# Rework of the group-norm statistics prologue: statistics shared between the vector and scalar engines, weights loaded earlier, weight-split schedule moved, and the first two matmul jobs reordered

A Trainium2 kernel in raw Bass, reviewed for correctness before it was run.

## The reference

~~~python
import numpy as np
import jax
import jax.numpy as jnp
def _softmax(x, axis=-1):
    return jax.nn.softmax(x, axis=axis)
def _gelu(x):
    return jax.nn.gelu(x, approximate=True)
def _silu(x):
    return jax.nn.silu(x)
def _sigmoid(x):
    return jax.nn.sigmoid(x)
def _layernorm(x, axis=-1, eps=1e-05):
    m = jnp.mean(x, axis=axis, keepdims=True)
    v = jnp.var(x, axis=axis, keepdims=True)
    return (x - m) / jnp.sqrt(v + eps)
def _scatter_add(tgt, idx, src, axis=0):
    return tgt.at[idx].add(src)
def _segment_sum(src, seg, n):
    return jax.ops.segment_sum(src, seg, n)
kernel_name = 'mk_conv_preact_d1_conv_nchw2048_r2_a66e94'
def setup_inputs(seed: int=0):
    np.random.seed(seed)
    _w = jnp.asarray
    def _rec_inputs():
        import jax
        import jax.numpy as jnp
        _gk = jax.random.key(seed)
        x = -9.26e-05 + 0.9999 * jax.random.normal(jax.random.fold_in(_gk, 1), (4, 1024, 48, 48), jnp.float32)
        return x
    x = _rec_inputs()
    def _L0_conv_setup():
        import jax, jax.numpy as jnp
        import numpy as np
        N, C, H, WD = (4, 1024, 48, 48)
        KH = 9
        key = jax.random.key(seed)
        k1, k2, k3 = jax.random.split(key, 3)
        fea = jax.random.normal(k1, (N, C, H, WD), dtype=jnp.float32)
        W = jax.random.normal(k2, (C, C, KH, 1), dtype=jnp.float32) * 0.01
        b = jax.random.normal(k3, (C,), dtype=jnp.float32) * 0.01
        return {'fea': fea, 'W': W, 'b': b}
    _L0_conv_all = _L0_conv_setup()
    _L0_conv_in = {k: v for k, v in _L0_conv_all.items() if k in ('W', 'b')}
    del _L0_conv_all
    return {'x': x, 'L0_conv_W': _L0_conv_in['W'], 'L0_conv_b': _L0_conv_in['b']}
def reference(x, L0_conv_W, L0_conv_b):
    import jax
    import jax.numpy as jnp
    def _L0_conv_ref(fea, W, b):
        import jax, jax.numpy as jnp
        import numpy as np
        N, C, H, WD = (4, 1024, 48, 48)
        KH = 9
        kh = W.shape[2]
        Wm = W[:, :, (kh - 1) // 2, 0]
        bb = b[None, :, None]
        def step(carry, x):
            new = jax.nn.relu(jnp.einsum('oc,ncw->now', Wm, carry) + bb) + x
            return (new, new)
        xs = jnp.moveaxis(fea, 2, 0)
        _, ys = jax.lax.scan(step, xs[0], xs[1:])
        down = jnp.concatenate([xs[:1], ys], axis=0)
        _, ys2 = jax.lax.scan(step, down[-1], down[:-1], reverse=True)
        stack = jnp.concatenate([ys2, down[-1:]], axis=0)
        return jnp.moveaxis(stack, 0, 2)
    def _gn(v, G=32, eps=1e-05):
        B_, C_, H_, W_ = v.shape
        g = v.reshape(B_, G, C_ // G, H_, W_)
        m = jnp.mean(g, axis=(2, 3, 4), keepdims=True)
        s = jnp.var(g, axis=(2, 3, 4), keepdims=True)
        return ((g - m) / jnp.sqrt(s + eps)).reshape(v.shape)
    def _ln_c(v, eps=1e-06):
        m = jnp.mean(v, axis=1, keepdims=True)
        s = jnp.var(v, axis=1, keepdims=True)
        return (v - m) / jnp.sqrt(s + eps)
    def _ln_t(v, eps=1e-05):
        m = jnp.mean(v, axis=-1, keepdims=True)
        s = jnp.var(v, axis=-1, keepdims=True)
        return (v - m) / jnp.sqrt(s + eps)
    def _to_tokens(v):
        B_, C_, H_, W_ = v.shape
        return v.reshape(B_, C_, H_ * W_).transpose(0, 2, 1)
    def _from_tokens(t, like):
        B_, C_, H_, W_ = like.shape
        return t.transpose(0, 2, 1).reshape(B_, C_, H_, W_)
    x = x + _L0_conv_ref(_gn(x), L0_conv_W, L0_conv_b)
    return x
_drawn_inputs = setup_inputs
def setup_inputs(seed=0):
    import zlib
    import numpy as np
    out = dict(_drawn_inputs(seed))
    spreads = {}
    factors = {'L0_conv_b': 8.0}
    for name, (base, spread) in spreads.items():
        noise = np.random.default_rng([zlib.crc32(name.encode()), seed]).standard_normal(out[name].shape)
        drawn = base * np.exp(spread * noise) if base else spread * noise
        out[name] = jnp.asarray(drawn.astype(out[name].dtype))
    for name, factor in factors.items():
        out[name] = (out[name] * factor).astype(out[name].dtype)
    return out
~~~

## The kernel before

This version passed the check below.

~~~python
from contextlib import ExitStack
import numpy as np
import concourse.bass as bass
from concourse import mybir
from concourse.alu_op_type import AluOpType as ALU
F32 = mybir.dt.float32
F32R = mybir.dt.float32r
ACT = mybir.ActivationFunctionType
P = 128
K = 8
KB = 4
C = 1024
H = 48
NI = 4
WIDTH = 48
COLS = NI * WIDTH
CHUNKS = 3
W16 = WIDTH // CHUNKS
Q = 64
HALF = 512
B32 = 32
QUADS = 4
GN_GROUP = 32
GN_EPS = 1e-5
BN_DIM = 6
RING = 8
GROUPS = H // RING
LAST = GROUPS - 1
STAT_CHUNKS = 4
TC = K // STAT_CHUNKS
ROWS = H - 1
STEPS = CHUNKS * ROWS * 2
DOWN = CHUNKS * ROWS
JOBS = STEPS + 1
XN_SLOTS = 4
ACT_QUADS = 2
BANKS = 8
W_TILES = 16
W_POOL = 13
LAST_PIECES = ((0, 2), (2, 4))
XN_AHEAD = 2
SLOTS = 6
def row_of(i):
    step = i // CHUNKS
    return step + 1 if step < ROWS else 2 * ROWS - 1 - step
def blocks_of(j):
    return ((j + 1) % 2, j % 2)
def first_done(i):
    return 2 * i + 1
def second_done(i):
    return 2 * i + 2
def members(j):
    return [i for i in (j - 1, j) if 0 <= i < STEPS]
def build(nc, x_rows, w_t, bias, down_rows, out_rows):
    with ExitStack() as ctx:
        def sb(name, shape, dt=F32):
            return ctx.enter_context(nc.sbuf_tensor(name, shape, dt))
        def sem(name):
            return ctx.enter_context(nc.semaphore(name))
        w_hi = sb("w_hi", [P, K, C], F32R)
        w_lo = sb("w_lo", [P, K, C], F32R)
        st_hi = sb("st_hi", [P, K, (SLOTS + 1) * Q], F32R)
        st_lo = sb("st_lo", [P, K, (SLOTS + 1) * Q], F32R)
        x_ring = sb("x_ring", [P, RING, K * COLS])
        d_ring = sb("d_ring", [P, RING, K * COLS])
        xn = sb("xn", [P, XN_SLOTS, K * Q])
        turn = sb("turn", [P, 3 * HALF])
        bias_sb = sb("bias_sb", [P, K])
        group_avg = sb("group_avg", [P, P])
        moments = sb("moments", [P, K * NI, 2])
        delta = sb("delta", [P, K * NI])
        spread = sb("spread", [P, K * NI])
        gn_mean = sb("gn_mean", [P, K * NI])
        gn_var = sb("gn_var", [P, K * NI])
        gn_root = sb("gn_root", [P, K * NI])
        gn_std = sb("gn_std", [P, K * NI])
        gn_rstd = sb("gn_rstd", [P, K * NI])
        eps = sb("eps", [P, 1])
        table_probe = sb("table_probe", [P, 1])
        bank = [ctx.enter_context(nc.psum_tensor(f"bank{b}", [P, HALF], F32)) for b in range(BANKS)]
        blocks = turn[:, 0:ACT_QUADS * P]
        channels = [turn[:, (1 + t) * HALF:(2 + t) * HALF].rearrange("p (k c) -> p k c", k=KB) for t in range(2)]
        bn = turn[:, 0:K * NI * GROUPS * BN_DIM].rearrange("p (c s) -> p c s", c=K * NI)
        raw_area = d_ring[:, 1:RING, :].rearrange("p r e -> p (r e)")
        w_raw = [raw_area[:, t * HALF:(t + 1) * HALF] for t in range(W_TILES)]
        def w_place(t):
            o, n = divmod(t, K)
            return o, KB * blocks_of(o)[n // KB] + n % KB
        def w_order(o, k):
            b = blocks_of(o).index(k // KB)
            return K * o + KB * b + k % KB
        def w_cols(w, o, k):
            return w[:, k, o * HALF:(o + 1) * HALF]
        def stat_cols(ring, i):
            return ring[:, :, i * WIDTH:(i + 1) * WIDTH]
        def x_chunk(h, c, k0=0, k1=K):
            row = x_ring[:, h % RING, :].rearrange("p (k n w) -> p k n w", k=K, n=NI)
            return row[:, k0:k1, :, c * W16:(c + 1) * W16]
        def d_chunk(h, c, k0=0, k1=K):
            row = d_ring[:, h % RING, :].rearrange("p (k c e) -> p k c e", k=K, c=CHUNKS)
            return row[:, k0:k1, c, :]
        def xn_chunk(i, k0=0, k1=K):
            return xn[:, i % XN_SLOTS, :].rearrange("p (k e) -> p k e", k=K)[:, k0:k1, :]
        def by_image(ap):
            return ap.rearrange("p k (n w) -> p k n w", n=NI)
        def table(t, k0=0, k1=K):
            v = t[:, :].rearrange("p (k n) -> p k n", k=K)[:, k0:k1, :]
            return v.unsqueeze(3).broadcast_to([P, k1 - k0, NI, W16])
        def places(i):
            return (SLOTS, 0) if i % SLOTS == 0 else (i % SLOTS,)
        def slot(st, at, k0, k1):
            return st[:, k0:k1, at * Q:(at + 1) * Q]
        def stationary(st, j, k):
            i = members(j)[0]
            at = places(i)[-1]
            return st[:, k, at * Q:at * Q + used(j)]
        def source(t, q, u):
            return t[q * B32:(q + 1) * B32, u * P:(u + 1) * P].rearrange("p (k a) -> p k a", k=KB)
        def target(j, q, u):
            return channels[j % 2][u * B32:(u + 1) * B32, :, q * B32:(q + 1) * B32]
        def used(j):
            return Q * len(members(j))
        def product_of(j, i):
            half = members(j).index(i)
            return channels[j % 2][:, :, half * Q:(half + 1) * Q]
        stat_loaded = [[sem(f"stat_loaded{a}_{c}") for c in range(STAT_CHUNKS)] for a in range(2)]
        last_loaded = [sem(f"last_loaded{k}") for k in range(K)]
        bias_loaded = sem("bias_loaded")
        w_loaded = [sem(f"w_loaded{t}") for t in range(W_TILES)]
        w_hi_ready = sem("w_hi_ready")
        w_lo_ready = sem("w_lo_ready")
        w_lo_rest_ready = sem("w_lo_rest_ready")
        stats_done = sem("stats_done")
        const_ready = sem("const_ready")
        bn_step = sem("bn_step")
        moments_ready = sem("moments_ready")
        mean_summed = sem("mean_summed")
        spread_ready = sem("spread_ready")
        var_summed = sem("var_summed")
        std_ready = sem("std_ready")
        gn_ready = sem("gn_ready")
        first_centred = sem("first_centred")
        first_row = sem("first_row")
        first_hi = sem("first_hi")
        first_lo = sem("first_lo")
        x_loaded = [sem(f"x_loaded{j}") for j in range(RING)]
        d_loaded = [sem(f"d_loaded{j}") for j in range(RING)]
        d_stored = [sem(f"d_stored{j}") for j in range(RING)]
        out_stored = [sem(f"out_stored{j}") for j in range(RING)]
        centred = sem("centred")
        xn_ready = sem("xn_ready")
        acc_ready = sem("acc_ready")
        blocks_ready = sem("blocks_ready")
        blocks_moved = sem("blocks_moved")
        direct_done = sem("direct_done")
        rectified = sem("rectified")
        y_ready = sem("y_ready")
        hi_ready = sem("hi_ready")
        lo_ready = sem("lo_ready")
        out_ready = sem("out_ready")
        last_made = sem("last_made")
        last_out = sem("last_out")
        block = ctx.enter_context(nc.Block())
        @block.sync
        def _(sp):
            for g in range(LAST):
                area = g % 2
                ring = (d_ring, x_ring)[area]
                h0 = H - RING * (g + 1)
                for c in range(STAT_CHUNKS):
                    if g >= 2:
                        sp.wait_ge(stats_done, (g - 2) * STAT_CHUNKS + c + 1)
                    cols = slice(c * TC * COLS, (c + 1) * TC * COLS)
                    sp.dma_start(ring[:, :, cols],
                                 x_rows[h0:h0 + RING, :, cols].rearrange("h p e -> p h e")
                                 ).then_inc(stat_loaded[area][c], 16)
            for k in range(K):
                if k % TC == 0:
                    sp.wait_ge(stats_done, (LAST - 2) * STAT_CHUNKS + k // TC + 1)
                cols = slice(k * COLS, (k + 1) * COLS)
                sp.dma_start(x_ring[:, :, cols], x_rows[0:RING, :, cols].rearrange("h p e -> p h e")
                             ).then_inc(last_loaded[k], 16)
            sp.wait_ge(stats_done, LAST * STAT_CHUNKS)
            for t in range(W_TILES):
                o, k = w_place(t)
                sp.dma_start(w_raw[t], w_t[k, :, o * HALF:(o + 1) * HALF]
                             ).then_inc(w_loaded[t], 16)
            sp.wait_ge(first_row, 4)
            sp.dma_start(down_rows[0, :, :], d_ring[:, 0, :]).then_inc(d_stored[0], 16)
            sp.dma_start(x_ring[:, 0, :], x_rows[RING, :, :]).then_inc(x_loaded[0], 16)
            for h in range(1, H - RING):
                sp.wait_ge(y_ready, second_done(CHUNKS * h - 1))
                sp.dma_start(down_rows[h, :, :], d_ring[:, h % RING, :]).then_inc(d_stored[h % RING], 16)
                sp.dma_start(x_ring[:, h % RING, :], x_rows[h + RING, :, :]).then_inc(x_loaded[h % RING], 16)
            for h in reversed(range(1, H)):
                sp.wait_ge(out_ready, CHUNKS * (H - h))
                sp.dma_start(out_rows[h, :, :], x_ring[:, h % RING, :]).then_inc(out_stored[h % RING], 16)
                if h >= RING:
                    sp.wait_ge(d_stored[h % RING], 16 * LAST)
                    sp.dma_start(d_ring[:, h % RING, :], down_rows[h - RING, :, :]).then_inc(d_loaded[h % RING], 16)
                above = h + 1
                if RING <= above < H:
                    sp.wait_ge(out_stored[above % RING], 16 * ((H - 1 - above) // RING + 1))
                    sp.dma_start(x_ring[:, above % RING, :], x_rows[above - RING, :, :]
                                 ).then_inc(x_loaded[above % RING], 16)
            upper = slice(KB * COLS, K * COLS)
            sp.wait_ge(out_ready, CHUNKS * H)
            sp.dma_start(out_rows[0, :, upper], x_ring[:, 0, upper]).then_inc(out_stored[0], 16)
            for n, (k0, k1) in enumerate(LAST_PIECES):
                cols = slice(k0 * COLS, k1 * COLS)
                sp.wait_ge(last_out, n + 1)
                sp.dma_start(out_rows[0, :, cols], x_ring[:, 0, cols]).then_inc(out_stored[0], 16)
            for r in range(RING):
                sp.wait_ge(out_stored[r], 16 * (GROUPS if r else GROUPS + len(LAST_PIECES)))
        @block.gpsimd
        def _(pool):
            for t in range(W_POOL):
                o, k = w_place(t)
                pool.wait_ge(w_hi_ready, t + 1)
                pool.tensor_tensor(w_cols(w_lo, o, k), w_raw[t], w_cols(w_hi, o, k).bitcast(F32),
                                   ALU.subtract).then_inc(w_lo_ready, 1)
            pool.wait_ge(gn_ready, 1)
            def normalise(i):
                h, c = row_of(i), i % CHUNKS
                if h >= RING:
                    pool.wait_ge(x_loaded[h % RING], 16 * (h // RING))
                if i >= XN_SLOTS:
                    pool.wait_ge(y_ready, second_done(i - XN_SLOTS))
                dst = by_image(xn_chunk(i))
                pool.tensor_tensor(dst, x_chunk(h, c), table(gn_mean), ALU.subtract).then_inc(centred, 1)
                pool.wait_ge(centred, i + 1)
                pool.tensor_tensor(dst, dst, table(gn_rstd), ALU.mult).then_inc(xn_ready, 1)
            def output(i):
                h, c = row_of(i), i % CHUNKS
                if h < H - RING:
                    pool.wait_ge(x_loaded[h % RING], 16 * (LAST + (H - 1 - h) // RING))
                if i == STEPS - 1:
                    pool.wait_ge(y_ready, first_done(i))
                    pool.tensor_tensor(x_chunk(h, c, KB, K), x_chunk(h, c, KB, K), by_image(d_chunk(h, c, KB, K)),
                                       ALU.add).then_inc(out_ready, 1)
                    return
                if i >= STEPS - CHUNKS:
                    pool.wait_ge(y_ready, second_done(i))
                pool.tensor_tensor(x_chunk(h, c), x_chunk(h, c), by_image(d_chunk(h, c)), ALU.add).then_inc(out_ready, 1)
            def split_lo(j, i):
                b = j % 2
                pool.wait_ge(hi_ready, first_done(i) if i == j else second_done(i))
                for at in places(i + CHUNKS):
                    final = pool.tensor_tensor(slot(st_lo, at, b * KB, (b + 1) * KB),
                                               d_chunk(row_of(i), i % CHUNKS, b * KB, (b + 1) * KB),
                                               slot(st_hi, at, b * KB, (b + 1) * KB).bitcast(F32), ALU.subtract)
                final.then_inc(lo_ready, 1)
            for i in range(XN_AHEAD):
                normalise(i)
            for j in range(JOBS):
                for i in members(j):
                    if i < STEPS - CHUNKS:
                        split_lo(j, i)
                if j + XN_AHEAD < DOWN:
                    normalise(j + XN_AHEAD)
                if DOWN - CHUNKS <= j - 1 < STEPS - 1:
                    output(j - 1)
            output(STEPS - 1)
        @block.scalar
        def _(act):
            act.dma_start(bias_sb[:, :], bias).then_inc(bias_loaded, 16)
            def w_round(t):
                o, k = w_place(t)
                act.wait_ge(w_loaded[t], 16)
                act.activation(w_cols(w_hi, o, k), w_raw[t], ACT.Copy).then_inc(w_hi_ready, 1)
            def first_split(n, c, k0, k1):
                act.wait_ge(first_row, n + 1)
                act.activation(slot(st_hi, c, k0, k1), d_chunk(0, c, k0, k1), ACT.Copy).then_inc(first_hi, 1)
            act.wait_ge(const_ready, 1)
            act.activation(table_probe[:, :], eps[:, 0:1], ACT.Sqrt)
            for t in range(3):
                w_round(t)
            act.wait_ge(var_summed, 1)
            act.activation(gn_std[:, :], bank[7][:, 0:K * NI], ACT.Sqrt, bias=eps[:, 0:1]).then_inc(std_ready, 1)
            for t in range(3, K):
                w_round(t)
            first_split(0, 0, KB, K)
            first_split(1, 0, 0, KB)
            for t in range(K, K + 3):
                w_round(t)
            first_split(2, 1, 0, K)
            for t in range(K + 3, W_TILES):
                w_round(t)
            first_split(3, 2, 0, K)
            act.wait_ge(bias_loaded, 16)
            def move_blocks(j):
                act.wait_ge(blocks_ready, j + 1)
                for u in range(ACT_QUADS):
                    for q in range(used(j) // B32):
                        final = act.activation(target(j, q, u), source(blocks, q, u), ACT.Copy)
                final.then_inc(blocks_moved, 1)
            def rectify(j):
                act.wait_ge(blocks_moved, j + 1)
                act.wait_ge(direct_done, j + 1)
                for kk in range(KB):
                    k = (j % 2) * KB + kk
                    cols = channels[j % 2][:, kk, 0:used(j)]
                    final = act.activation(cols, cols, ACT.Relu, bias=bias_sb[:, k:k + 1])
                    if j == JOBS - 1 and kk + 1 == LAST_PIECES[0][1]:
                        final.then_inc(rectified, 1)
                final.then_inc(rectified, 1)
            def split_hi(j, i):
                b = j % 2
                act.wait_ge(y_ready, first_done(i) if i == j else second_done(i))
                for at in places(i + CHUNKS):
                    final = act.activation(slot(st_hi, at, b * KB, (b + 1) * KB),
                                           d_chunk(row_of(i), i % CHUNKS, b * KB, (b + 1) * KB), ACT.Copy)
                final.then_inc(hi_ready, 1)
            for j in range(JOBS):
                move_blocks(j)
                rectify(j)
                for i in members(j):
                    if i < STEPS - CHUNKS:
                        split_hi(j, i)
        @block.vector
        def _(dve):
            dve.memset(group_avg[:, :], 0.0).then_inc(bn_step, 1)
            dve.wait_ge(bn_step, 1)
            for q in range(0, P, GN_GROUP):
                dve.memset(group_avg[q:q + GN_GROUP, q:q + GN_GROUP], 1.0 / GN_GROUP)
            dve.memset(eps[:, :], GN_EPS).then_inc(const_ready, 1)
            def channel_stats(ring, g, tiles):
                for i in range(tiles.start * NI, tiles.stop * NI):
                    final = dve.bn_stats(bn[:, i, g * BN_DIM:(g + 1) * BN_DIM], stat_cols(ring, i))
                return final
            for g in range(LAST):
                for c in range(STAT_CHUNKS):
                    dve.wait_ge(stat_loaded[g % 2][c], 16 * (g // 2 + 1))
                    channel_stats((d_ring, x_ring)[g % 2], g, range(c * TC, (c + 1) * TC)).then_inc(stats_done, 1)
            def channel_moments(k):
                dve.wait_ge(stats_done, LAST * STAT_CHUNKS + k + 1)
                for i in range(k * NI, (k + 1) * NI):
                    final = dve.bn_aggr(moments[:, i, :], bn[:, i, :])
                final.then_inc(moments_ready, 1)
            for k in range(K):
                dve.wait_ge(last_loaded[k], 16)
                channel_stats(x_ring, LAST, range(k, k + 1)).then_inc(stats_done, 1)
                if k >= 1:
                    channel_moments(k - 1)
            channel_moments(K - 1)
            dve.wait_ge(mean_summed, 1)
            dve.wait_ge(moments_ready, K)
            dve.tensor_tensor(delta[:, :], moments[:, :, 0], bank[6][:, 0:K * NI], ALU.subtract).then_inc(bn_step, 1)
            dve.wait_ge(bn_step, 2)
            dve.tensor_tensor(spread[:, :], delta[:, :], delta[:, :], ALU.mult).then_inc(bn_step, 1)
            dve.wait_ge(bn_step, 3)
            dve.tensor_tensor(spread[:, :], spread[:, :], moments[:, :, 1], ALU.add).then_inc(spread_ready, 1)
            dve.tensor_copy(gn_mean[:, :], bank[6][:, 0:K * NI]).then_inc(bn_step, 1)
            dve.wait_ge(var_summed, 1)
            dve.wait_ge(std_ready, 1)
            dve.reciprocal(gn_root[:, :], gn_std[:, :]).then_inc(bn_step, 1)
            dve.tensor_scalar(gn_var[:, :], bank[7][:, 0:K * NI], GN_EPS, None, ALU.add).then_inc(bn_step, 1)
            dve.wait_ge(bn_step, 5)
            dve.tensor_tensor(spread[:, :], gn_root[:, :], gn_root[:, :], ALU.mult).then_inc(bn_step, 1)
            dve.wait_ge(bn_step, 7)
            dve.scalar_tensor_tensor(out=delta[:, :], in0=spread[:, :], scalar=-0.5, in1=gn_var[:, :],
                                     op0=ALU.mult, op1=ALU.mult).then_inc(bn_step, 1)
            dve.wait_ge(bn_step, 8)
            dve.scalar_tensor_tensor(out=gn_rstd[:, :], in0=delta[:, :], scalar=1.5, in1=gn_root[:, :],
                                     op0=ALU.add, op1=ALU.mult).then_inc(gn_ready, 1)
            def first_normalise(n, c, k0, k1):
                dst = by_image(d_chunk(0, c, k0, k1))
                dve.tensor_tensor(dst, x_chunk(0, c, k0, k1), table(gn_mean, k0, k1), ALU.subtract
                                  ).then_inc(first_centred, 1)
                dve.wait_ge(first_centred, n + 1)
                dve.tensor_tensor(dst, dst, table(gn_rstd, k0, k1), ALU.mult).then_inc(first_row, 1)
            def first_split(n, c, k0, k1):
                dve.wait_ge(first_hi, n + 1)
                dve.tensor_tensor(slot(st_lo, c, k0, k1), d_chunk(0, c, k0, k1),
                                  slot(st_hi, c, k0, k1).bitcast(F32), ALU.subtract).then_inc(first_lo, 1)
            dve.wait_ge(gn_ready, 1)
            first_normalise(0, 0, KB, K)
            first_normalise(1, 0, 0, KB)
            first_split(0, 0, KB, K)
            first_split(1, 0, 0, KB)
            first_normalise(2, 1, 0, K)
            first_normalise(3, 2, 0, K)
            first_split(2, 1, 0, K)
            for t in range(W_POOL, W_TILES):
                o, k = w_place(t)
                dve.wait_ge(w_hi_ready, t + 1)
                dve.tensor_tensor(w_cols(w_lo, o, k), w_raw[t], w_cols(w_hi, o, k).bitcast(F32),
                                  ALU.subtract).then_inc(w_lo_rest_ready, 1)
            first_split(3, 2, 0, K)
            def turn_blocks(j):
                dve.wait_ge(acc_ready, j + 1)
                dve.transpose(blocks[0:used(j), :], bank[j % BANKS][0:used(j), 0:ACT_QUADS * P]).then_inc(blocks_ready, 1)
                if j >= 2:
                    dve.wait_ge(y_ready, first_done(j - 2))
                for u in range(ACT_QUADS, QUADS):
                    for q in range(used(j) // B32):
                        final = dve.transpose(target(j, q, u), source(bank[j % BANKS], q, u))
                final.then_inc(direct_done, 1)
            def make_half(j, i):
                h, c, b = row_of(i), i % CHUNKS, j % 2
                here = d_chunk(h, c, b * KB, (b + 1) * KB)
                if i < DOWN:
                    dve.wait_ge(xn_ready, i + 1)
                    if h >= RING:
                        dve.wait_ge(d_stored[h % RING], 16 * (h // RING))
                    addend = xn_chunk(i, b * KB, (b + 1) * KB)
                else:
                    if h < H - RING:
                        dve.wait_ge(d_loaded[h % RING], 16 * ((H - 1 - h) // RING))
                    addend = here
                dve.tensor_tensor(here, product_of(j, i), addend, ALU.add).then_inc(y_ready, 1)
            for j in range(JOBS - 1):
                turn_blocks(j)
                dve.wait_ge(rectified, j + 1)
                for i in members(j):
                    make_half(j, i)
            turn_blocks(JOBS - 1)
            c = CHUNKS - 1
            dve.wait_ge(d_loaded[0], 16 * LAST)
            dve.wait_ge(x_loaded[0], 16 * 2 * LAST)
            for n, (k0, k1) in enumerate(LAST_PIECES):
                dve.wait_ge(rectified, JOBS + n)
                made = product_of(JOBS - 1, STEPS - 1)[:, k0:k1, :]
                dve.tensor_tensor(made, made, d_chunk(0, c, k0, k1), ALU.add).then_inc(last_made, 1)
                dve.wait_ge(last_made, n + 1)
                dve.tensor_tensor(x_chunk(0, c, k0, k1), x_chunk(0, c, k0, k1), by_image(made), ALU.add
                                  ).then_inc(last_out, 1)
        @block.tensor
        def _(pe):
            pe.wait_ge(const_ready, 1)
            pe.wait_ge(moments_ready, K)
            pe.matmul(bank[6][:, 0:K * NI], group_avg[:, :], moments[:, :, 0],
                      start=True, stop=True).then_inc(mean_summed, 1)
            pe.wait_ge(spread_ready, 1)
            pe.matmul(bank[7][:, 0:K * NI], group_avg[:, :], spread[:, :],
                      start=True, stop=True).then_inc(var_summed, 1)
            def wait_w(ready, rest, o, k):
                t = w_order(o, k)
                if rest is None or t < W_POOL:
                    pe.wait_ge(ready, t + 1)
                else:
                    pe.wait_ge(rest, t - W_POOL + 1)
            def wait_split(ready, first, j, n):
                if j == 0 and n in (0, KB):
                    pe.wait_ge(first, 1 + n // KB)
                elif j in (1, 2) and n == 0:
                    pe.wait_ge(first, 2 + j)
                elif j >= CHUNKS and j < STEPS:
                    if n == 0:
                        pe.wait_ge(ready, first_done(j - CHUNKS))
                    elif n == KB:
                        pe.wait_ge(ready, second_done(j - CHUNKS))
            for j in range(JOBS):
                o = j % 2
                out = bank[j % BANKS][0:used(j), :]
                if j >= BANKS:
                    pe.wait_ge(direct_done, j - BANKS + 1)
                for n in range(K):
                    k = KB * blocks_of(j)[n // KB] + n % KB
                    final = n == K - 1
                    wait_split(hi_ready, first_hi, j, n)
                    if j < 2:
                        wait_w(w_hi_ready, None, o, k)
                    pe.matmul(out, stationary(st_hi, j, k), w_cols(w_hi, o, k), start=(n == 0), stop=False)
                    if j < 2:
                        wait_w(w_lo_ready, w_lo_rest_ready, o, k)
                    pe.matmul(out, stationary(st_hi, j, k), w_cols(w_lo, o, k), start=False, stop=False)
                    wait_split(lo_ready, first_lo, j, n)
                    last = pe.matmul(out, stationary(st_lo, j, k), w_cols(w_hi, o, k), start=False, stop=final)
                    if final:
                        last.then_inc(acc_ready, 1)
def kernel(x, L0_conv_W, L0_conv_b):
    import concourse.bacc as bacc
    from concourse.bass_utils import run_bass_kernel_spmd
    x, w, b = np.asarray(x), np.asarray(L0_conv_W), np.asarray(L0_conv_b)
    N, C_, H_, W = x.shape
    tap = (w.shape[2] - 1) // 2
    def by_quadrant(a):
        lead = a.shape[:-1]
        split = a.reshape(lead + (2, KB, QUADS, B32))
        return np.ascontiguousarray(np.swapaxes(split, -3, -2)).reshape(lead + (C_,))
    x_rows = np.ascontiguousarray(x.reshape(N, K, P, H_, W).transpose(3, 2, 1, 0, 4)).reshape(H_, P, K * N * W)
    w_t = by_quadrant(w[:, :, tap, 0].T).reshape(K, P, C_)
    bias = np.ascontiguousarray(b.reshape(K, P).T)
    nc = bacc.Bacc("TRN2", target_bir_lowering=False, num_devices=1)
    arrays = {"x_rows": x_rows, "w_t": w_t, "bias": bias}
    ins = [nc.dram_tensor(name, a.shape, F32, kind="ExternalInput").ap() for name, a in arrays.items()]
    down_rows = nc.dram_tensor("down_rows", x_rows.shape, F32, kind="Internal").ap()
    out_rows = nc.dram_tensor("out_rows", x_rows.shape, F32, kind="ExternalOutput").ap()
    build(nc, *ins, down_rows, out_rows)
    got = run_bass_kernel_spmd(nc, [arrays], core_ids=[0]).results[0]["out_rows"]
    return np.ascontiguousarray(got.reshape(H_, P, K, N, W).transpose(3, 2, 1, 0, 4)).reshape(N, C_, H_, W)
~~~

## The change

The change shortens the prologue before the recurrent scan. The scalar engine takes two of the eight channel blocks per row group and builds (count, mean, sum of squared deviations) triples by hand. The first five groups are aggregated early, so only the last group's contribution is left once its data lands. Half the weights load and round before the last group, all low-part weight splits move to the pool engine, and the first two jobs reorder their three products so that late operands are consumed last, with a few warm-up matmuls ahead of them.

~~~diff
--- before.py
+++ after.py
@@ -25,20 +25,25 @@
 BN_DIM = 6
 RING = 8
 GROUPS = H // RING
 LAST = GROUPS - 1
-STAT_CHUNKS = 4
-TC = K // STAT_CHUNKS
+LOADS = (((0, 2), (2, 4), (4, 8)),) + (((0, 4), (4, 8)),) * (LAST - 1) + (((0, 2), (2, 4), (4, 6), (6, 7), (7, 8)),)
+EARLY = RING * COLS // NI * LAST
+WARM = 8
+ACT_BLOCKS = ((3, 7),) * LAST + ((1, 5),)
+LAST_MOMENTS = ((), (0, 1), (2, 3), (4,), (6, 5, 7))
+LAST_PIECES = ((0, 2), (2, 4))
 ROWS = H - 1
 STEPS = CHUNKS * ROWS * 2
 DOWN = CHUNKS * ROWS
 JOBS = STEPS + 1
 XN_SLOTS = 4
 ACT_QUADS = 2
 BANKS = 8
 W_TILES = 16
-W_POOL = 13
-LAST_PIECES = ((0, 2), (2, 4))
+W_FRONT = 8
+W_ROUNDED = 12
+W_SPLIT = 10
 XN_AHEAD = 2
 SLOTS = 6
 def row_of(i):
     step = i // CHUNKS
@@ -76,24 +81,40 @@
         gn_std = sb("gn_std", [P, K * NI])
         gn_rstd = sb("gn_rstd", [P, K * NI])
         eps = sb("eps", [P, 1])
         table_probe = sb("table_probe", [P, 1])
+        act_neg = sb("act_neg", [P, GROUPS, 2, NI])
         bank = [ctx.enter_context(nc.psum_tensor(f"bank{b}", [P, HALF], F32)) for b in range(BANKS)]
         blocks = turn[:, 0:ACT_QUADS * P]
         channels = [turn[:, (1 + t) * HALF:(2 + t) * HALF].rearrange("p (k c) -> p k c", k=KB) for t in range(2)]
-        bn = turn[:, 0:K * NI * GROUPS * BN_DIM].rearrange("p (c s) -> p c s", c=K * NI)
-        raw_area = d_ring[:, 1:RING, :].rearrange("p r e -> p (r e)")
-        w_raw = [raw_area[:, t * HALF:(t + 1) * HALF] for t in range(W_TILES)]
+        bn = turn[:, 0:K * NI * LAST * BN_DIM].rearrange("p (c s) -> p c s", c=K * NI)
+        bn_late = turn[:, K * NI * LAST * BN_DIM:K * NI * (LAST * BN_DIM + BN_DIM + 3)].rearrange("p (c s) -> p c s", c=K * NI)
+        def act_stat(g, k):
+            images = slice(k * NI, (k + 1) * NI)
+            return bn[:, images, 3 * g:3 * g + 3] if g < LAST else bn_late[:, images, 3:6]
+        def act_count(g, k1):
+            return sum(len(ks) for ks in ACT_BLOCKS[:g]) + sum(k < k1 for k in ACT_BLOCKS[g])
         def w_place(t):
             o, n = divmod(t, K)
             return o, KB * blocks_of(o)[n // KB] + n % KB
         def w_order(o, k):
             b = blocks_of(o).index(k // KB)
             return K * o + KB * b + k % KB
         def w_cols(w, o, k):
             return w[:, k, o * HALF:(o + 1) * HALF]
+        raw_area = d_ring[:, 1:RING, :].rearrange("p r e -> p (r e)")
+        w_raw = [raw_area[:, t * HALF:(t + 1) * HALF] for t in range(W_TILES)]
+        def landing(g):
+            return x_ring if g % 2 == 0 or g == LAST else d_ring
+        def stats_count(g, k1):
+            return sum(len(p) for p in LOADS[:g]) + [b for _, b in LOADS[g]].index(k1) + 1
+        def stats_free(g, k1):
+            older = g - 1 if g == LAST else g - 2
+            return stats_count(older, min(b for _, b in LOADS[older] if b >= k1))
         def stat_cols(ring, i):
             return ring[:, :, i * WIDTH:(i + 1) * WIDTH]
+        def spare(n):
+            return xn[:, n, 0:RING * WIDTH].rearrange("p (r w) -> p r w", r=RING)
         def x_chunk(h, c, k0=0, k1=K):
             row = x_ring[:, h % RING, :].rearrange("p (k n w) -> p k n w", k=K, n=NI)
             return row[:, k0:k1, :, c * W16:(c + 1) * W16]
         def d_chunk(h, c, k0=0, k1=K):
@@ -122,18 +143,20 @@
             return Q * len(members(j))
         def product_of(j, i):
             half = members(j).index(i)
             return channels[j % 2][:, :, half * Q:(half + 1) * Q]
-        stat_loaded = [[sem(f"stat_loaded{a}_{c}") for c in range(STAT_CHUNKS)] for a in range(2)]
-        last_loaded = [sem(f"last_loaded{k}") for k in range(K)]
+        stat_loaded = [[sem(f"stat_loaded{g}_{n}") for n in range(len(LOADS[g]))] for g in range(GROUPS)]
         bias_loaded = sem("bias_loaded")
         w_loaded = [sem(f"w_loaded{t}") for t in range(W_TILES)]
         w_hi_ready = sem("w_hi_ready")
         w_lo_ready = sem("w_lo_ready")
-        w_lo_rest_ready = sem("w_lo_rest_ready")
         stats_done = sem("stats_done")
         const_ready = sem("const_ready")
+        act_summed = sem("act_summed")
+        act_read = sem("act_read")
+        act_means = sem("act_means")
         bn_step = sem("bn_step")
+        early_ready = sem("early_ready")
         moments_ready = sem("moments_ready")
         mean_summed = sem("mean_summed")
         spread_ready = sem("spread_ready")
         var_summed = sem("var_summed")
@@ -162,30 +185,30 @@
         last_out = sem("last_out")
         block = ctx.enter_context(nc.Block())
         @block.sync
         def _(sp):
+            def load_group(g):
+                ring = landing(g)
+                h0 = H - RING * (g + 1)
+                for n, (k0, k1) in enumerate(LOADS[g]):
+                    if g >= 2:
+                        sp.wait_ge(stats_done, stats_free(g, k1))
+                        sp.wait_ge(act_read, act_count(g - 1 if g == LAST else g - 2, k1))
+                    cols = slice(k0 * COLS, k1 * COLS)
+                    sp.dma_start(ring[:, :, cols], x_rows[h0:h0 + RING, :, cols].rearrange("h p e -> p h e")
+                                 ).then_inc(stat_loaded[g][n], 16)
+            def load_weights(t):
+                o, k = w_place(t)
+                sp.dma_start(w_raw[t], w_t[k, :, o * HALF:(o + 1) * HALF]).then_inc(w_loaded[t], 16)
             for g in range(LAST):
-                area = g % 2
-                ring = (d_ring, x_ring)[area]
-                h0 = H - RING * (g + 1)
-                for c in range(STAT_CHUNKS):
-                    if g >= 2:
-                        sp.wait_ge(stats_done, (g - 2) * STAT_CHUNKS + c + 1)
-                    cols = slice(c * TC * COLS, (c + 1) * TC * COLS)
-                    sp.dma_start(ring[:, :, cols],
-                                 x_rows[h0:h0 + RING, :, cols].rearrange("h p e -> p h e")
-                                 ).then_inc(stat_loaded[area][c], 16)
-            for k in range(K):
-                if k % TC == 0:
-                    sp.wait_ge(stats_done, (LAST - 2) * STAT_CHUNKS + k // TC + 1)
-                cols = slice(k * COLS, (k + 1) * COLS)
-                sp.dma_start(x_ring[:, :, cols], x_rows[0:RING, :, cols].rearrange("h p e -> p h e")
-                             ).then_inc(last_loaded[k], 16)
-            sp.wait_ge(stats_done, LAST * STAT_CHUNKS)
-            for t in range(W_TILES):
-                o, k = w_place(t)
-                sp.dma_start(w_raw[t], w_t[k, :, o * HALF:(o + 1) * HALF]
-                             ).then_inc(w_loaded[t], 16)
+                load_group(g)
+            sp.wait_ge(stats_done, stats_count(LAST - 2, K))
+            sp.wait_ge(act_read, act_count(LAST - 2, K))
+            for t in range(W_FRONT):
+                load_weights(t)
+            load_group(LAST)
+            for t in range(W_FRONT, W_TILES):
+                load_weights(t)
             sp.wait_ge(first_row, 4)
             sp.dma_start(down_rows[0, :, :], d_ring[:, 0, :]).then_inc(d_stored[0], 16)
             sp.dma_start(x_ring[:, 0, :], x_rows[RING, :, :]).then_inc(x_loaded[0], 16)
             for h in range(1, H - RING):
@@ -213,14 +236,18 @@
             for r in range(RING):
                 sp.wait_ge(out_stored[r], 16 * (GROUPS if r else GROUPS + len(LAST_PIECES)))
         @block.gpsimd
         def _(pool):
-            for t in range(W_POOL):
+            def w_split(t):
                 o, k = w_place(t)
                 pool.wait_ge(w_hi_ready, t + 1)
                 pool.tensor_tensor(w_cols(w_lo, o, k), w_raw[t], w_cols(w_hi, o, k).bitcast(F32),
                                    ALU.subtract).then_inc(w_lo_ready, 1)
-            pool.wait_ge(gn_ready, 1)
+            for t in range(W_SPLIT):
+                w_split(t)
+            pool.wait_ge(first_row, 2)
+            for t in range(W_SPLIT, W_TILES):
+                w_split(t)
             def normalise(i):
                 h, c = row_of(i), i % CHUNKS
                 if h >= RING:
                     pool.wait_ge(x_loaded[h % RING], 16 * (h // RING))
@@ -272,20 +299,41 @@
                 act.wait_ge(first_row, n + 1)
                 act.activation(slot(st_hi, c, k0, k1), d_chunk(0, c, k0, k1), ACT.Copy).then_inc(first_hi, 1)
             act.wait_ge(const_ready, 1)
             act.activation(table_probe[:, :], eps[:, 0:1], ACT.Sqrt)
-            for t in range(3):
+            def block_moments(g, k):
+                count = act_count(g, k + 1)
+                piece = [k < b for _, b in LOADS[g]].index(True)
+                neg = act_neg[:, g, ACT_BLOCKS[g].index(k), :]
+                act.wait_ge(stat_loaded[g][piece], 16)
+                for n in range(NI):
+                    final = act.activation(spare(n), stat_cols(landing(g), k * NI + n), ACT.Identity,
+                                           scale=-1.0 / (RING * WIDTH), accum_out=neg[:, n:n + 1])
+                final.then_inc(act_summed, 1)
+                act.wait_ge(act_summed, count)
+                for n in range(NI):
+                    final = act.activation(spare(n), stat_cols(landing(g), k * NI + n), ACT.Square,
+                                           bias=neg[:, n:n + 1], accum_out=act_stat(g, k)[:, n, 2:3])
+                final.then_inc(act_read, 1)
+                act.activation(act_stat(g, k)[:, :, 1], neg, ACT.Copy, scale=-1.0).then_inc(act_means, 1)
+                act.wait_ge(act_read, count)
+            for g in range(LAST):
+                for k in ACT_BLOCKS[g]:
+                    block_moments(g, k)
+            for t in range(W_FRONT):
+                w_round(t)
+            for k in ACT_BLOCKS[LAST]:
+                block_moments(LAST, k)
+            for t in range(W_FRONT, W_ROUNDED):
                 w_round(t)
             act.wait_ge(var_summed, 1)
             act.activation(gn_std[:, :], bank[7][:, 0:K * NI], ACT.Sqrt, bias=eps[:, 0:1]).then_inc(std_ready, 1)
-            for t in range(3, K):
-                w_round(t)
             first_split(0, 0, KB, K)
             first_split(1, 0, 0, KB)
-            for t in range(K, K + 3):
+            for t in range(W_ROUNDED, W_ROUNDED + 2):
                 w_round(t)
             first_split(2, 1, 0, K)
-            for t in range(K + 3, W_TILES):
+            for t in range(W_ROUNDED + 2, W_TILES):
                 w_round(t)
             first_split(3, 2, 0, K)
             act.wait_ge(bias_loaded, 16)
             def move_blocks(j):
@@ -322,28 +370,48 @@
             dve.memset(group_avg[:, :], 0.0).then_inc(bn_step, 1)
             dve.wait_ge(bn_step, 1)
             for q in range(0, P, GN_GROUP):
                 dve.memset(group_avg[q:q + GN_GROUP, q:q + GN_GROUP], 1.0 / GN_GROUP)
+            for g in range(GROUPS):
+                for k in ACT_BLOCKS[g]:
+                    dve.memset(act_stat(g, k)[:, :, 0], float(RING * WIDTH))
             dve.memset(eps[:, :], GN_EPS).then_inc(const_ready, 1)
-            def channel_stats(ring, g, tiles):
-                for i in range(tiles.start * NI, tiles.stop * NI):
-                    final = dve.bn_stats(bn[:, i, g * BN_DIM:(g + 1) * BN_DIM], stat_cols(ring, i))
+            def channel_stats(g, k0, k1):
+                ring = landing(g)
+                for i in range(k0 * NI, k1 * NI):
+                    if i // NI in ACT_BLOCKS[g]:
+                        continue
+                    out = bn[:, i, g * BN_DIM:(g + 1) * BN_DIM] if g < LAST else bn_late[:, i, 0:BN_DIM]
+                    final = dve.bn_stats(out, stat_cols(ring, i))
                 return final
             for g in range(LAST):
-                for c in range(STAT_CHUNKS):
-                    dve.wait_ge(stat_loaded[g % 2][c], 16 * (g // 2 + 1))
-                    channel_stats((d_ring, x_ring)[g % 2], g, range(c * TC, (c + 1) * TC)).then_inc(stats_done, 1)
-            def channel_moments(k):
-                dve.wait_ge(stats_done, LAST * STAT_CHUNKS + k + 1)
-                for i in range(k * NI, (k + 1) * NI):
-                    final = dve.bn_aggr(moments[:, i, :], bn[:, i, :])
-                final.then_inc(moments_ready, 1)
-            for k in range(K):
-                dve.wait_ge(last_loaded[k], 16)
-                channel_stats(x_ring, LAST, range(k, k + 1)).then_inc(stats_done, 1)
-                if k >= 1:
-                    channel_moments(k - 1)
-            channel_moments(K - 1)
+                for n, (k0, k1) in enumerate(LOADS[g]):
+                    dve.wait_ge(stat_loaded[g][n], 16)
+                    channel_stats(g, k0, k1).then_inc(stats_done, 1)
+            dve.memset(bn_late[:, :, BN_DIM:BN_DIM + 1], float(EARLY))
+            dve.wait_ge(stats_done, stats_count(LAST - 1, K))
+            dve.wait_ge(act_means, act_count(LAST - 1, K))
+            for i in range(K * NI):
+                have = bn[:, i, 0:3 * LAST] if i // NI in ACT_BLOCKS[0] else bn[:, i, :]
+                final = dve.bn_aggr(bn_late[:, i, BN_DIM + 1:BN_DIM + 3], have)
+            final.then_inc(early_ready, 1)
+            dve.wait_ge(early_ready, 1)
+            early_var = bn_late[:, :, BN_DIM + 2]
+            dve.tensor_scalar(early_var, early_var, float(EARLY), None, ALU.mult).then_inc(early_ready, 1)
+            def channel_moments(blocks_of_channels):
+                for k in blocks_of_channels:
+                    by_act = k in ACT_BLOCKS[LAST]
+                    if by_act:
+                        dve.wait_ge(act_means, act_count(LAST, k + 1))
+                    for i in range(k * NI, (k + 1) * NI):
+                        final = dve.bn_aggr(moments[:, i, :], bn_late[:, i, 3 if by_act else 0:])
+                    final.then_inc(moments_ready, 1)
+            dve.wait_ge(early_ready, 2)
+            for n, (k0, k1) in enumerate(LOADS[LAST]):
+                dve.wait_ge(stat_loaded[LAST][n], 16)
+                channel_stats(LAST, k0, k1).then_inc(stats_done, 1)
+                dve.wait_ge(stats_done, stats_count(LAST, k1))
+                channel_moments(LAST_MOMENTS[n])
             dve.wait_ge(mean_summed, 1)
             dve.wait_ge(moments_ready, K)
             dve.tensor_tensor(delta[:, :], moments[:, :, 0], bank[6][:, 0:K * NI], ALU.subtract).then_inc(bn_step, 1)
             dve.wait_ge(bn_step, 2)
@@ -378,15 +446,10 @@
             first_normalise(1, 0, 0, KB)
             first_split(0, 0, KB, K)
             first_split(1, 0, 0, KB)
             first_normalise(2, 1, 0, K)
+            first_split(2, 1, 0, K)
             first_normalise(3, 2, 0, K)
-            first_split(2, 1, 0, K)
-            for t in range(W_POOL, W_TILES):
-                o, k = w_place(t)
-                dve.wait_ge(w_hi_ready, t + 1)
-                dve.tensor_tensor(w_cols(w_lo, o, k), w_raw[t], w_cols(w_hi, o, k).bitcast(F32),
-                                  ALU.subtract).then_inc(w_lo_rest_ready, 1)
             first_split(3, 2, 0, K)
             def turn_blocks(j):
                 dve.wait_ge(acc_ready, j + 1)
                 dve.transpose(blocks[0:used(j), :], bank[j % BANKS][0:used(j), 0:ACT_QUADS * P]).then_inc(blocks_ready, 1)
@@ -433,14 +496,10 @@
                       start=True, stop=True).then_inc(mean_summed, 1)
             pe.wait_ge(spread_ready, 1)
             pe.matmul(bank[7][:, 0:K * NI], group_avg[:, :], spread[:, :],
                       start=True, stop=True).then_inc(var_summed, 1)
-            def wait_w(ready, rest, o, k):
-                t = w_order(o, k)
-                if rest is None or t < W_POOL:
-                    pe.wait_ge(ready, t + 1)
-                else:
-                    pe.wait_ge(rest, t - W_POOL + 1)
+            for n in range(WARM):
+                pe.matmul(bank[5][:, 0:P], group_avg[:, :], group_avg[:, :], start=True, stop=True)
             def wait_split(ready, first, j, n):
                 if j == 0 and n in (0, KB):
                     pe.wait_ge(first, 1 + n // KB)
                 elif j in (1, 2) and n == 0:
@@ -449,27 +508,46 @@
                     if n == 0:
                         pe.wait_ge(ready, first_done(j - CHUNKS))
                     elif n == KB:
                         pe.wait_ge(ready, second_done(j - CHUNKS))
-            for j in range(JOBS):
-                o = j % 2
-                out = bank[j % BANKS][0:used(j), :]
+            def hi_hi(j, n):
+                o, k = j % 2, KB * blocks_of(j)[n // KB] + n % KB
+                wait_split(hi_ready, first_hi, j, n)
+                if j < 2:
+                    pe.wait_ge(w_hi_ready, w_order(o, k) + 1)
+                return pe.matmul(bank[j % BANKS][0:used(j), :], stationary(st_hi, j, k), w_cols(w_hi, o, k),
+                                 start=(n == 0), stop=False)
+            def hi_lo(j, n, final=False):
+                o, k = j % 2, KB * blocks_of(j)[n // KB] + n % KB
+                if j < 2:
+                    pe.wait_ge(w_lo_ready, w_order(o, k) + 1)
+                return pe.matmul(bank[j % BANKS][0:used(j), :], stationary(st_hi, j, k), w_cols(w_lo, o, k),
+                                 start=False, stop=final)
+            def lo_hi(j, n, final=False):
+                o, k = j % 2, KB * blocks_of(j)[n // KB] + n % KB
+                wait_split(lo_ready, first_lo, j, n)
+                return pe.matmul(bank[j % BANKS][0:used(j), :], stationary(st_lo, j, k), w_cols(w_hi, o, k),
+                                 start=False, stop=final)
+            for n in range(K):
+                hi_hi(0, n)
+                hi_lo(0, n)
+            for n in range(K):
+                done = lo_hi(0, n, n == K - 1)
+            done.then_inc(acc_ready, 1)
+            for n in range(K):
+                hi_hi(1, n)
+                lo_hi(1, n)
+            for n in range(K):
+                done = hi_lo(1, n, n == K - 1)
+            done.then_inc(acc_ready, 1)
+            for j in range(2, JOBS):
                 if j >= BANKS:
                     pe.wait_ge(direct_done, j - BANKS + 1)
                 for n in range(K):
-                    k = KB * blocks_of(j)[n // KB] + n % KB
-                    final = n == K - 1
-                    wait_split(hi_ready, first_hi, j, n)
-                    if j < 2:
-                        wait_w(w_hi_ready, None, o, k)
-                    pe.matmul(out, stationary(st_hi, j, k), w_cols(w_hi, o, k), start=(n == 0), stop=False)
-                    if j < 2:
-                        wait_w(w_lo_ready, w_lo_rest_ready, o, k)
-                    pe.matmul(out, stationary(st_hi, j, k), w_cols(w_lo, o, k), start=False, stop=False)
-                    wait_split(lo_ready, first_lo, j, n)
-                    last = pe.matmul(out, stationary(st_lo, j, k), w_cols(w_hi, o, k), start=False, stop=final)
-                    if final:
-                        last.then_inc(acc_ready, 1)
+                    hi_hi(j, n)
+                    hi_lo(j, n)
+                    done = lo_hi(j, n, n == K - 1)
+                done.then_inc(acc_ready, 1)
 def kernel(x, L0_conv_W, L0_conv_b):
     import concourse.bacc as bacc
     from concourse.bass_utils import run_bass_kernel_spmd
     x, w, b = np.asarray(x), np.asarray(L0_conv_W), np.asarray(L0_conv_b)
~~~

## The check

The check is the build for the chip, then a run in the instruction-level simulator with its race detector on. The run must end, and the outputs must be finite and agree with the reference within bounds. The ways it can end:

A. it passes
B. a data race: two accesses to the same memory (SBUF, PSUM or DRAM) that nothing orders, a PSUM bank conflict among them
C. a semaphore race: a wait that different increments can meet, or an increment or clear that is not ordered with a wait and can change what the wait sees
D. deadlock or hang: instructions wait on each other for ever, whether the build finds the cycle, the simulator stops, or the run times out
E. NaN or inf turns up in an output or on the way
F. wrong values: finite, but they differ from the reference by more than the check allows
G. a read of memory that was never written or still holds another tile's data, or an access out of bounds
H. the build refuses the kernel: no space, an operand or instruction that the hardware rules do not allow, or a check of the builder such as low-precision accumulation
I. the chip stops the program with an error

## The review, before the run

**Landing rings.** `landing(g)` gives x, d, x, d, x, x.
- Before group 2, `stats_free` yields 2 and 3 and `act_count` yields 1 and 2. Group 3 waits for 4/5 and 3/4, and group 4 for 6/7 and 5/6.
- The last group waits for stats 10, 10, 11, 11, 11 and act_read 8, 9, 9, 9, 10. Only k=3 and k=7 are read by the scalar engine in group 4, so each piece waits for at least the reads it overwrites.
- Weights enter `d_ring[:, 1:RING, :]` after stats 9 and act_read 8, which is the end of group 3. Sixteen tiles take 8192 of 10752 elements.

**Raw weights against the scan.** Row 1 holds tiles 0–2. The first `make_half` follows acc_ready 1, and job 0 has by then waited for `w_lo_ready` 8. Row 2 is written from job 3, after job 1 has waited for 16.

**Statistics storage.**
- `bn` takes 32·30 = 960 floats and `bn_late` 32·9 = 288, so both end at 1248 of `turn`'s 1536.
- Scalar-engine blocks 3 and 7 fill `bn[..., 0:15]`, and `have` reads exactly 15. Blocks 1 and 5 of the last group fill 3:6, and the final aggregation starts at 3. No unwritten float is read.
- The count memsets precede `const_ready`, which the scalar engine waits for.
- DVE waits for `act_means` 10, 11 and 12. Each increment sits behind the Squares in the same stream, in the file's existing pattern of one increment covering earlier instructions.
- Later reuse of `turn` as `blocks` and `channels` follows `moments_ready` 8 and `act_means` 12.

**Same-engine dependences.**
- `neg` is read after `act_summed`. The `spare` scratch is rewritten after `act_summed` or `act_read`.
- The in-place `early_var` scaling waits for early_ready 1, and its consumer for 2.
- Pool writes `xn` only after `first_row` 2. That follows DVE's wait for `act_means` 12, so the scratch writes are finished. The same wait covers `gn_mean`, `gn_rstd` and the last x load.

**Counts.**
- `LAST_MOMENTS` lists all eight blocks once, so `moments_ready` reaches 8. Each block's piece is already loaded when it is listed.
- `w_round` runs 0–7, 8–11, 12–13, 14–15. `w_split` runs 0–9, 10–15. Both match `w_order(o, k) + 1`.
- Each `stat_loaded` semaphore now receives one DMA only.

**Deadlock.**
- The scalar engine's last-group blocks follow only weight rounds 0–7, whose loads SP issues before that group.
- DVE's `first_split(2)` needs first_hi 3, which needs first_row 3, already produced by `first_normalise(2)`. `first_normalise(3)` then releases the fourth split.
- Pool's wait for `first_row` 2 comes after ten splits. Those need only w_hi_ready 10, which the scalar engine reaches before it waits for `var_summed`.

**Matmuls.**
- Each job has one start at n=0 and one stop on its last product. All 24 products remain, and `acc_ready` rises once per job.
- Jobs 1 and 2 wait for first_hi and first_lo counts 3 and 4, matching the split order.
- The warm-up writes bank 5, which nobody else touches before job 5. That job starts with start=True. The Trainium skill's PSUM page says matmul writes land in issue order, so the repeated overwrites need no semaphore unless the detector is stricter.

**Numerics.** Identity scaled by −1/384 with an accumulator gives −mean, and Square with that bias gives the sum of squared deviations over 384 values. The early variance times 1920 puts it in the same form. This is a valid pooled variance with unequal counts, provided `bn_aggr` takes count, mean and count·variance triples and accepts an odd number of them.

**Space and build.** SBUF totals about 208.7 thousand bytes per partition, under the roughly 213 thousand usable. No removed constant or semaphore is still referenced.

**Least trusted place.** The hand-made triples fed to `dve.bn_aggr`: lengths 15 and 9 are odd triple counts, and the layout is assumed rather than shown. The unsynchronised warm-up writes come second.

A 0.82, B 0.05, C 0.01, D 0.02, E 0.01, F 0.05, G 0.01, H 0.03, I 0.00.

Forecast: A.

## The result

The version passed the check. It also gave the right result on a Trainium2 chip.

## Why

The riskiest new piece is the hand-built statistics. For an image of a block that the scalar engine owns, DVE writes the count with `dve.memset(act_stat(g, k)[:, :, 0], float(RING * WIDTH))`. Identity with `scale=-1.0 / (RING * WIDTH)` leaves −mean over 384 values, and Square with that bias accumulates the sum of squared deviations. A Copy with `scale=-1.0` restores the mean.

The early aggregate covers `EARLY` = 1920 values, and its variance is multiplied by 1920, so it has the same form before the last `bn_aggr`. Without that multiplication the pooled variance would be about 385/2304 of the true one when the means are close. Normalised values would then be about 2.4 times too large (not run). The pass shows that `bn_aggr` accepts the five-triple and three-triple inputs; no page states that contract.

Unwritten floats are avoided by index. Blocks 3 and 7 fill `bn[:, i, 0:15]`, and `have` takes `0:3 * LAST` for them. Blocks 1 and 5 of the last group fill columns 3 to 5 of `bn_late`, and the last aggregation starts at 3. Taking all of `bn[:, i, :]` would have read 15 floats that this stage never wrote (not run).

Two counters separate two facts. `act_read` rises after the Squares and frees the ring. `act_means` rises after the Copy and frees the triples. DVE waits for `act_means` 10, then 11 and 12. Waiting on `act_read` there would leave the mean's write unordered with `bn_aggr` (not run).

The last group lands in `x_ring`, where group 4 also is. `older = g - 1 if g == LAST else g - 2` and the matching `act_count` give stats waits 10, 10, 11, 11, 11 and `act_read` waits 8, 9, 9, 9, 10. With `g - 2` in both places, the loads could overwrite group 4 while it is being read (not run).

Weights enter rows 1 to 6 of `d_ring` after `stats_count(LAST - 2, K)` = 9 and `act_count(LAST - 2, K)` = 8, the end of group 3, its last statistics tenant. Row 1 holds tiles 0 to 2. Its first scan write follows job 0, whose matmuls waited for `w_lo_ready` 8. Row 2 is first written in job 3, after job 1 waited for 16.

The scratch `spare(n)` lies in `xn`. On the scalar engine its rewrites follow `act_summed` and `act_read` waits. Pool writes `xn` only after `pool.wait_ge(first_row, 2)`. `first_row` 2 follows `gn_ready`, which follows `moments_ready` 8 and `act_means` 12. The same chain replaces the removed `gn_ready` wait.

No cycle arises. In SP's code the first eight weight loads precede `load_group(LAST)`. In the scalar engine's code rounds 0 to 7 precede its last-group blocks and rounds 8 to 11 precede the wait for `var_summed`. Pool's first ten splits need only `w_hi_ready` 10. DVE no longer waits on `w_hi_ready`.

The reordered jobs keep all 24 products. Each has one start at `n == 0`, one stop on its last product and one `acc_ready` increment. The warm-up overwrites bank 5 on the same engine, and job 5 opens that bank with a start. The detector accepted this.

The evidence does not settle whether every new wait is needed, since no run leaves one out. It also does not isolate the scalar engine's accumulator: only the final output was compared.

## On a chip

The chip run gave the right result, but a simulator pass and that result leave open whether every overlap of engines and DMAs at other chip timings was met. The Trainium skill's VectorE page reports that a dependent Vector instruction can read stale data on a chip with no semaphore between; here waits such as `dve.wait_ge(early_ready, 2)` stand in the code for that case.

## The review in hindsight

The forecast was right. The deciding step was working the ring handover with numbers: "The last group waits for stats 10, 10, 11, 11, 11 and act_read 8, 9, 9, 9, 10." That settled the one place where two consecutive groups share a ring and two engines read it. The index checks, "`have` reads exactly 15" and the start at 3 in the final aggregation, closed the unwritten-read risk in the same way.

Its two stated doubts were the contract of `bn_aggr` and the warm-up writes into bank 5. The text could not close the first, and the review said so ("the layout is assumed rather than shown"). The run closed both for the inputs this kernel uses.

One small gap remains: for job 0 it did not spell out the per-half waits. `wait_split` asks for `first_hi` and `first_lo` counts 1 at `n == 0` and 2 at `n == KB`, and the split order (upper half, then lower) matches `blocks_of(0)`. The omission changed nothing.

## What to carry to other kernels

When statistics are shared between engines, give each fact its own counter, one for "input no longer read" and one for "result complete", and work out its value at every wait. When one step in an alternating buffer scheme breaks the alternation, recompute which earlier tenant each load must wait for, and include every engine that reads it. When partial moments are merged by hand, check that every part carries count, mean and sum of squared deviations in the same units, and that the aggregated slice covers only written columns.
